# A change to a kernel

A Trainium2 kernel in raw Bass. Each change is traced through the code before it is run; then its result is given, and at the end why.

## The inputs

From the reference program:

~~~python
kernel_name = 'mk_gnn_resnorm_d4_gnn_r8_5fb842'
~~~

The reference program's inputs, by name, type and shape:

~~~text
x: float32 [12500, 64]
src: int32 [200000]
dst: int32 [200000]
edge_attr_16: float32 [200000, 16]
edge_attr_2: float32 [200000, 2]
L0_gnn_W_fc: float32 [64, 64]
L0_gnn_W_attn: float32 [1, 386]
L0_gnn_W_edge: float32 [2, 2]
L0_gnn_W_e2n: float32 [64, 2]
L0_gnn_W_m1: float32 [64, 64]
L0_gnn_W_m2: float32 [64, 64]
L2_gnn_W_att1: float32 [144, 144]
L2_gnn_b_att1: float32 [144]
L2_gnn_W_att2: float32 [1, 144]
L2_gnn_b_att2: float32 [1]
L2_gnn_W_lin: float32 [64, 64]
L2_gnn_b_lin: float32 [64]
L2_gnn_W_ih: float32 [192, 64]
L2_gnn_b_ih: float32 [192]
L2_gnn_W_hh: float32 [192, 64]
L2_gnn_b_hh: float32 [192]
L3_gnn_W: float32 [1, 128]
L3_gnn_b: float32 [1]
~~~

## The kernel

This version passes the check below. Parts that the changes do not touch are left out, as marked.

~~~python
from contextlib import ExitStack
import concourse.bass as bass
from concourse import mybir
F32 = mybir.dt.float32
BF16 = mybir.dt.bfloat16
I32 = mybir.dt.int32
ALU = mybir.AluOpType
ACT = mybir.ActivationFunctionType
AX = mybir.AxisListType.X
P = 128
NODES, D = 12500, 64
EDGES = 200000
NB = -(-NODES // P)
LASTN = NODES - (NB - 1) * P
EP, EK = 125, 1600
# ... lines 16 to 25 left out
HC = 16
HSTEPS = EK // HC
# ... lines 28 to 46 left out
    def done(self, s):
        return self.sem, (s + 1) * self.k + self.base
# ... lines 49 to 82 left out
def build(nc, A, out):
    V, PE, AC, GP = nc.vector, nc.tensor, nc.scalar, nc.gpsimd
    with ExitStack() as top:
# ... lines 86 to 100 left out
        node = {k: dram(f"node_{k}", (1 + N2,)) for k in "ds"}
# ... lines 102 to 109 left out
        banks = top.enter_context(nc.psum_tensor("banks", [P, 8 * 512], F32))
        ps = [banks[:, i * 512:(i + 1) * 512] for i in range(8)]
# ... lines 112 to 115 left out
        same = {k: marks[:, i, :] for i, k in enumerate("ds")}
        carry = {k: marks[:, 2 + i, :] for i, k in enumerate("ds")}
        base = sbt(top, "base", [P, W])
        node0 = {k: sbt(top, f"node0_{k}", [P, 1], I32) for k in "ds"}
        first_end = {k: sbt(top, f"first_end_{k}", [P, 1], I32) for k in "ds"}
        through = {k: sbt(top, f"through_{k}", [P, 1]) for k in "ds"}
        seed_at = {k: sbt(top, f"seed_at_{k}", [P, NB], I32) for k in "ds"}
        end_at = {k: sbt(top, f"end_at_{k}", [P, NB], I32) for k in "ds"}
# ... lines 124 to 126 left out
        e2_raw = sbt(top, "e2_raw", [P, E2 * EK])
        e2_all = e2_raw[0:EP, :].rearrange("p (k e) -> p k e", e=E2)
# ... lines 129 to 142 left out
        now, prior = work[:, 0:W], work[:, W:2 * W]
        powers = work[:].rearrange("p (v b t f) -> p v b t f", v=2, b=CHUNK, t=2)
        before = sbt(layer0, "before", [P, P])
# ... lines 146 to 160 left out
        keys = {k: sbt(setup, f"key_{k}", [EP, EK], I32) for k in "ds"}
        eid = sbt(setup, "eid", [EP, EK], I32)
# ... lines 163 to 171 left out
        for k in "sd":
            sorting[k] = dict(stage=sem(f"stage_{k}"), flipped=sem(f"flipped_{k}"), kept=sem(f"kept_{k}"),
# ... lines 174 to 250 left out
        def steps_between():
# ... lines 252 to 256 left out
            begun = i
            gaps = [n for n in range(LAST_MOVE) if n + 1 not in MOVES]
            rest, past = 2 * HSTEPS - i - IN_MOVE["d"] * len(MOVES), 0
            for n in range(LAST_MOVE):
                if n + 1 in MOVES:
                    table["d", n] = range(i, i + IN_MOVE["d"])
                else:
                    past += 1
                    upto = rest * past // len(gaps)
                    table["d", n] = range(i, i + upto - rest * (past - 1) // len(gaps))
                i = table["d", n].stop
            return table, begun
        STEPS_AT, BEGUN = steps_between()
        def between(o, n):
            return STEPS_AT.get((o, n), range(0))
        def sort_vector(dve, o, loads, meanwhile):
            s = sorting[o]
            n_words = 1 + E2 * bool(loads)
            for e in PLAN:
                n, k, j, side = e["n"], e["k"], e["j"], e["side"]
                if e["signs"] is not None:
                    V.tensor_scalar(key[1 - e["signs"]][:], key[e["signs"]][:], sign[:, 0:1], None,
                                    ALU.mult).then_inc(s["stage"], 1)
                    dve.wait_ge(s["stage"], e["ops"] - 1)
                if e["move"] is not None:
                    dve.wait_ge(s["kept"], (e["move"][0] + 1) * 4 * n_words)
                flipped = in_rows(j) and j == k - 1
                by_mask = loads and not flipped
                a, b = key[side][:], key[1 - side][:]
                ins, outs = pairs(a, k, j), pairs(b, k, j)
                if loads:
                    for (lo, hi, up), m in zip(ins, swap_views(k, j)):
                        if flipped:
                            ins_m = V.scalar_tensor_tensor(m, hi, -1.0, lo, ALU.mult, ALU.is_lt if up else ALU.is_gt)
                        else:
                            ins_m = V.tensor_tensor(m, lo, hi, ALU.is_gt if up else ALU.is_lt)
                for (lo, hi, up), (to_lo, to_hi, _) in zip(ins, outs if not by_mask else []):
                    for to, op in ((to_lo, ALU.min if up else ALU.max), (to_hi, ALU.max if up else ALU.min)):
                        if flipped:
                            ins_ = V.scalar_tensor_tensor(to, hi, -1.0, lo, ALU.mult, op)
                        else:
                            ins_ = V.tensor_tensor(to, lo, hi, op)
                if loads:
                    low = 1 << address_bit(j)
                    (ins_m if by_mask else ins_).then_inc(s["swap"], 1)
                    dve.wait_ge(s["swap"], n + 1)
                    if by_mask:
                        dve.wait_ge(s["copied"], copies_until(n) + 1)
                        key_was, key_to = (key[i].rearrange("p (x j l) -> p x j l", j=2, l=low) for i in (side, 1 - side))
                        for i in range(2):
                            V.copy_predicated(key_to[:, :, i, :], swap.rearrange("p (x l) -> p x l", l=low),
                                              key_was[:, :, 1 - i, :])
                    m = swap.rearrange("p (x l) -> p x l", l=low)[:, None, :, :].to_broadcast([P, E2, TC // 2 // low, low])
                    was, to = halves(loads[e["load_side"]], j), halves(loads[1 - e["load_side"]], j)
                    for i in range(2):
                        dve.wait_ge(s["copied"], copies_until(n + 1) - 1 + i)
                        ins_ = V.copy_predicated(to[i], m, was[1 - i])
                ins_.then_inc(s["stage"], 1)
                meanwhile(n)
                dve.wait_ge(s["stage"], e["ops"])
        side = 0
        for e in PLAN:
            e["load_from"] = side
            if e["move"] is not None:
                side ^= 1
            e["load_side"] = side
            side ^= 1
        LOAD_SORTED = side
        sorting["d"]["swap"] = sem("swap_d")
        def sort_tensor(pe, o, loads, meanwhile):
            s = sorting[o]
            n_words = 1 + E2 * bool(loads)
            used = 0
            for e in PLAN:
                if e["move"] is None:
                    for i in between(o, e["n"] - 1):
                        meanwhile(i)
                    continue
                i, want, side, ops = e["move"]
                pe.wait_ge(s["stage"], ops)
# ... lines 337 to 345 stand in the diff
                                a.rearrange("p (r c) -> p c r", c=TC // P)[:, f, :]
                            mm = PE.matmul(bank[:, c * P:(c + 1) * P], from_, ident[:], start=True, stop=True,
                                           is_transpose=True, skip_group_check=True)
                        mm.then_inc(s["flipped"], 1)
                        used += 1
                    steps = between(o, e["n"] - 1)
                    for i in steps[w:] if w == n_words - 1 else steps[w:w + 1]:
                        meanwhile(i)
            pe.wait_ge(s["kept"], used)
        def sort_scalar(act, o, loads):
            s = sorting[o]
            used = 0
            for e in PLAN:
                n, k, j = e["n"], e["k"], e["j"]
                if e["move"] is not None:
                    i, want, side, ops = e["move"]
                    for w, to in enumerate([key[1 - side]] + ([loads[1 - e["load_from"]][:, w, :] for w in range(E2)]
# ... lines 363 to 369 stand in the diff
                                bank = bank.rearrange("p (c r) -> p c r", r=P)
                            if w == 0 and want == "rows" and k < LEVELS:
                                ins = AC.activation(o_, bank, ACT.Copy, scale=sign[:, k - FREE:k - FREE + 1])
                            else:
                                ins = AC.copy(o_, bank)
                            ins.then_inc(s["kept"], 1)
                            used += 1
                if loads:
                    if e["move"] is not None:
                        act.wait_ge(s["kept"], used)
                    elif e["ops"] > 1:
                        act.wait_ge(s["stage"], e["ops"] - 1)
                    if not (in_rows(j) and j == k - 1):
                        AC.copy(key[1 - e["side"]][:], key[e["side"]][:]).then_inc(s["copied"], 1)
                    was, to = halves(loads[e["load_side"]], j), halves(loads[1 - e["load_side"]], j)
                    for i in range(2):
                        AC.copy(to[i], was[i]).then_inc(s["copied"], 1)
        ready = {k: sem(f"ready_{k}") for k in "ds"}
        make = Chain(sem("make"))
        def setup_gpsimd(pool):
            link = lambda ins: consts.link(pool, ins)
            link(GP.memset(zeros[:], 0.0))
            link(GP.iota(eid[:], [[1, EK]], base=0, channel_multiplier=EK))
            link(GP.iota(sign_i[:, 0:1], [[0, 1]], base=0, channel_multiplier=1))
            link(GP.memset(ones[:], 1.0))
            link(GP.affine_select(out=ident[:], in_=ones[:], compare_op=ALU.is_equal, fill=0.0, base=0,
                                  pattern=[[-1, P]], channel_multiplier=1))
            link(GP.affine_select(out=before[:], in_=ones[:], compare_op=ALU.is_gt, fill=0.0, base=0,
                                  pattern=[[1, P]], channel_multiplier=-1))
        N_CONSTS = 6
        N_ZERO = 2 * D + 2 + 4 + 2
        def setup_sync(sp):
            for k, a in (("s", "src"), ("d", "dst")):
                sp.dma_start(keys[k][:], A[a].rearrange("(p k) -> p k", p=EP)).then_inc(loaded, 16)
            weights_sync(sp)
            sp.dma_start(x_t, A["x_t"]).then_inc(w_loaded, 16)
            sp.dma_start(e2_all, A["e2"].rearrange("(p k) e -> p k e", p=EP)).then_inc(e2_in, 16)
            sp.dma_start(X[:, 0:NB - 1, :],
                         A["x"][0:(NB - 1) * P, :].rearrange("(b p) f -> p b f", p=P)).then_inc(x_loaded, 16)
            sp.wait_ge(padded, 1)
            sp.dma_start(X[0:LASTN, NB - 1, :], A["x"][(NB - 1) * P:, :]).then_inc(x_loaded, 16)
            sp.wait_ge(consts.sem, 1)
            z64 = seeds64[0:NQ, :].rearrange("(p c) f -> p (c f)", p=P)
            for i in range(2 * D):
                sp.dma_start(z64[:, i * (W // 2):(i + 1) * (W // 2)], zeros[:]).then_inc(zeroed, 16)
            z1 = seeds1[0:NQ, :].rearrange("(p c) f -> p (c f)", p=P)
            for i in range(2):
                sp.dma_start(z1[:, i * (W // 2):(i + 1) * (W // 2)], zeros[:, 0:W // 2]).then_inc(zeroed, 16)
            for l in range(4):
                sp.dma_start(sums[l][NQ:, :].rearrange("(p c) f -> p (c f)", p=P),
                             zeros[:, 0:2 * RW[l]]).then_inc(zeroed, 16)
            sp.wait_ge(minus, 1)
            for k in "ds":
                sp.dma_start(node[k][None, 0:1], sign[0:1, 7:8]).then_inc(zeroed, 16)
            sp.wait_ge(zs["kept"].sem, Z_GROUPS)
            sp.dma_start(table[0].rearrange("(b p) w -> p b w", p=P), Z).then_inc(stored, 16)
            sp.wait_ge(zeroed, 16 * N_ZERO)
            sp.wait_ge(stored, 16)
        minus = sem("minus")
        def signs_vector(dve):
            link = lambda ins: make.link(dve, ins)
            V.memset(X[:, NB - 1, :], 0.0).then_inc(padded, 1)
            dve.wait_ge(consts.sem, 3)
            for m in range(1, 7):
                link(V.tensor_scalar(sign_i[:, m:m + 1], sign_i[:, 0:1], m, 1, ALU.logical_shift_right,
                                     ALU.bitwise_and))
            link(V.tensor_scalar(sign_i[:, 0:1], sign_i[:, 0:1], 1, None, ALU.bitwise_and))
            link(V.tensor_scalar(sign[:, 0:7], sign_i[:, 0:7], -2.0, 1.0, ALU.mult, ALU.add))
            V.memset(sign[:, 7:8], -1.0).then_inc(minus, 1)
        def keys_s_vector(dve):
            link = lambda ins: make.link(dve, ins)
            a, b = key[0][0:EP, 0:EK].bitcast(I32), key[1][0:EP, 0:EK].bitcast(I32)
            link(V.memset(key[0][:].bitcast(I32), PAD_S))
            dve.wait_ge(loaded, 32)
            link(V.tensor_scalar(a, keys["s"][:], float(FOLD), 64.0, ALU.is_ge, ALU.mult))
            link(V.scalar_tensor_tensor(b, keys["s"][:], 32.0, a, ALU.add, ALU.add))
            link(V.scalar_tensor_tensor(a, b, EID_BITS, eid[:], ALU.logical_shift_left, ALU.bitwise_or))
            link(V.tensor_scalar(b, a, 31, -1, ALU.arith_shift_right, ALU.bitwise_xor))
            link(V.scalar_tensor_tensor(a, b, -2147483648, a, ALU.bitwise_or, ALU.bitwise_xor))
        def decode_s_vector(dve):
# ... lines 450 to 466 left out
        sorted_out = {k: sem(f"sorted_out_{k}") for k in "ds"}
        flags_in = {k: sem(f"flags_in_{k}") for k in "ds"}
# ... lines 469 to 491 left out
        def take_gpsimd(pool):
            pool.wait_ge(e_ids_in, 16)
            def one(s, r, u):
                if u % E_SAVE == 0 and later(s, RING):
                    pool.wait_ge(*e_saved[u // E_SAVE].done(r - 1))
                paced = BEGUN + s * (2 * HSTEPS - BEGUN) // ESTEPS
                pool.wait_ge(*hist["ds"[paced // HSTEPS]]["hot"].done(paced % HSTEPS))
# ... lines 499 to 515 left out
            for h in range(2):
                sp.wait_ge(*e_saved[h].done((ESAVES + 1 - h) // 2 - 1))
        nodes0 = ExitStack()
        digit = {k: work[0:EP, i * EK:(i + 1) * EK].bitcast(BF16).rearrange("p (j c) -> p j c", j=2)
                 for i, k in enumerate("ds")}
        digit_i = eid
        count_j = sbt(nodes0, "count_j", [P, P, HC], BF16)
        chain = Chain(sem("nodes0_chain"))
        link0 = lambda dve, ins: chain.link(dve, ins)
        iotas = sem("iotas")
        def iotas_gpsimd(pool):
            GP.iota(count_j[:], [[1, P], [0, HC]], base=0, channel_multiplier=0,
                    allow_small_or_imprecise_dtypes=True).then_inc(iotas, 1)
            GP.iota(node_no[:], [[P, NB]], base=0, channel_multiplier=1,
                    allow_small_or_imprecise_dtypes=True).then_inc(iotas, 1)
            GP.iota(p_no[:], [[0, 1]], base=0, channel_multiplier=W,
                    allow_small_or_imprecise_dtypes=True).then_inc(iotas, 1)
        def flags_sync(sp, k):
            if k == "s":
                sp.wait_ge(flags_free, 1)
            sp.dma_start(now, node[k][1:1 + NQ].rearrange("(p c) -> p c", p=P)).then_inc(flags_in[k], 16)
            sp.dma_start(prior, node[k][0:NQ].rearrange("(p c) -> p c", p=P)).then_inc(flags_in[k], 16)
        flags_free = sem("flags_free")
        def flags_vector(dve, k):
            link = lambda ins: link0(dve, ins)
            dve.wait_ge(flags_in[k], 32)
            link(V.tensor_tensor(same[k][:], now[:], prior[:], ALU.is_equal))
            link(V.tensor_copy(node0[k][:], now[:, 0:1]))
            link(V.tensor_scalar(carry[k][:], same[k][:], -1.0, CUT, ALU.add, ALU.mult))
            link(V.tensor_tensor_scan(now[:], same[k][:], ones[:, 0:1].to_broadcast([P, W]), 1.0, ALU.mult, ALU.mult))
            link(V.tensor_reduce(stat[:, 0:1], now[:], AX, ALU.add))
            link(V.tensor_scalar(through[k][:], stat[:, 0:1], float(W), None, ALU.is_equal))
            link(V.tensor_scalar(stat[:, 1:2], stat[:, 0:1], -1.0, 0.0, ALU.add, ALU.max))
            link(V.tensor_tensor(stat[:, 1:2], stat[:, 1:2], p_no[:], ALU.add))
            ins = V.tensor_copy(first_end[k][:], stat[:, 1:2])
            link(ins)
        def keys_d_vector(dve):
            link = lambda ins: make.link(dve, ins)
            a, b = key[0][0:EP, 0:EK].bitcast(I32), key[1][0:EP, 0:EK].bitcast(I32)
            link(V.memset(key[0][:].bitcast(I32), PAD_D))
            link(V.tensor_scalar(b, keys["d"][:], float(LOW_KEY), None, ALU.add))
            link(V.scalar_tensor_tensor(a, b, SRC_BITS, keys["s"][:], ALU.logical_shift_left, ALU.bitwise_or))
            dve.wait_ge(e2_in, 16)
            for w in range(E2):
                link(V.memset(load_e[0][:, w, :], 0.0))
                link(V.tensor_copy(load_e[0][0:EP, w, 0:EK], e2_all[:, :, w]))
            V.memset(stat[:, 6:7], 0).then_inc(paired, 1)
            dve.wait_ge(paired, 1)
        e2_in, paired = sem("e2_in"), sem("paired")
        def decode_d_vector(dve):
            link = lambda ins: make.link(dve, ins)
            a, b = key[SORTED][:].bitcast(I32), key[1 - SORTED][:].bitcast(I32)
            V.tensor_scalar(to_order(b), in_order(a), (1 << SRC_BITS) - 1, None, ALU.bitwise_and).then_inc(ready["d"], 1)
            dve.wait_ge(ready["d"], 1)
            link(V.tensor_scalar(a, a, SRC_BITS, None, ALU.logical_shift_right))
            V.tensor_scalar(to_order(work[:, 0:TC]), in_order(a), -float(LOW_KEY), None,
                            ALU.add).then_inc(ready["d"], 1)
        tidied = sem("tidied")
        def store_d_scalar(act):
            act.wait_ge(ready["d"], 1)
            act.dma_start(dsrc.rearrange("(p c) -> p c", p=P),
                          key[1 - SORTED][:].bitcast(I32)).then_inc(sorted_out["d"], 16)
            act.wait_ge(sorting["d"]["stage"], N_STAGES)
            AC.copy(load_e[1 - LOAD_SORTED].rearrange("p e (h c) -> p e h c", h=1 << ROW_TOP),
                    load_e[LOAD_SORTED].rearrange("p e (c h) -> p e h c", h=1 << ROW_TOP)).then_inc(tidied, 1)
            act.wait_ge(ready["d"], 2)
            act.dma_start(node["d"][1:].rearrange("(p c) -> p c", p=P), work[:, 0:TC]).then_inc(sorted_out["d"], 16)
            act.wait_ge(tidied, 1)
            for w in range(E2):
                act.dma_start(e_sorted[w].rearrange("(p c) -> p c", p=P),
                              load_e[1 - LOAD_SORTED][:, w, :]).then_inc(sorted_out["d"], 16)
            act.wait_ge(sorted_out["d"], 64)
        def e2_sync(sp):
            for w in range(E2):
                sp.dma_start(e2_d[:, w, :], e_sorted[w][0:NQ].rearrange("(p c) -> p c", p=P)).then_inc(e2_back, 16)
        e2_back = sem("e2_back")
        hist = {k: dict(hot=again("hist_hot", 2, HSTEPS), summed=again("hist_sum", 1, HSTEPS)) for k in "ds"}
        def digits_vector(dve, k):
            link = lambda ins: link0(dve, ins)
            link(V.tensor_scalar(digit_i[:], keys[k][:], P - 1, None, ALU.bitwise_and))
# ... lines 596 to 610 stand in the diff
            i = "ds".index(k)
            dve.wait_ge(*hist[k]["summed"].done(HSTEPS - 1))
            V.tensor_copy(degree[k], ps[i][:, 0:NB]).then_inc(degree_in, 1)
        def hist_tensor(pe):
            def one(i):
                k, s = "ds"[i // HSTEPS], i % HSTEPS
                pe.wait_ge(*hist[k]["hot"].done(s))
                for c in range(HC):
                    mm = PE.matmul(ps["ds".index(k)][:, 0:NB], hot[0][0:EP, i % HOTS, :, c], hot[1][0:EP, i % HOTS, 0:NB, c],
                                   start=s == 0 and c == 0, stop=True, skip_group_check=True)
                mm.then_inc(hist[k]["summed"].sem, 1)
            return one
        placed = {k: sem(f"placed_{k}") for k in "ds"}
        degree_in = sem("degree_in")
        def place_bank(k):
            return ps[0][:, P:3 * P] if k == "d" else ps[6][:, 0:2 * P]
        def places_tensor(pe, k):
            counts = place_bank(k)
            pe.wait_ge(degree_in, 1 + "ds".index(k))
            PE.matmul(counts[:, 0:NB], before[:], degree[k], start=True, stop=True)
            PE.matmul(counts[:, P:P + NB], ones[:], degree[k], start=True, stop=True).then_inc(placed[k], 1)
        def places_vector(dve, k):
            link = lambda ins: link0(dve, ins)
            dve.wait_ge(degree_in, 1 + "ds".index(k))
            dve.wait_ge(placed[k], 1)
            counts = place_bank(k)
            s, e, none = spot[:, 0, 0, :], spot[:, 0, 1, :], spot[:, 1, 0, :]
            both = spot[:, 0, :, :]
            f, r, g = spot[:, 2, :, :], spot[:, 3, :, :], spot[:, 4, :, :]
            tmp = spot[:, 5, 0, :]
            link(V.tensor_copy(tmp, counts[:, P:P + NB]))
            link(V.tensor_tensor_scan(s, tmp, ones[:, 0:1].to_broadcast([P, NB]), 0.0, ALU.add, ALU.mult))
            link(V.tensor_tensor(s, s, tmp, ALU.subtract))
            link(V.tensor_tensor(s, s, counts[:, 0:NB], ALU.add))
            link(V.scalar_tensor_tensor(e, degree[k], -1.0, s, ALU.add, ALU.add))
            link(V.tensor_scalar(none, degree[k], 0.0, None, ALU.is_equal))
            link(V.tensor_scalar(f, both, 1.0 / W, None, ALU.mult))
            link(V.tensor_copy(spot_i[:], f))
            link(V.tensor_copy(f, spot_i[:]))
            link(V.scalar_tensor_tensor(r, f, -float(W), both, ALU.mult, ALU.add))
            link(V.tensor_scalar(g, r, 0.0, None, ALU.is_lt))
            link(V.tensor_tensor(f, f, g, ALU.subtract))
            link(V.tensor_scalar(g, r, float(W), None, ALU.is_ge))
            link(V.tensor_tensor(f, f, g, ALU.add))
            link(V.tensor_tensor(tmp, f[:, 0, :], f[:, 1, :], ALU.not_equal))
            link(V.scalar_tensor_tensor(f[:, 1, :], f[:, 1, :], float(SPECIAL), e, ALU.add, ALU.subtract))
            link(V.tensor_tensor(tmp, tmp, f[:, 1, :], ALU.mult))
            link(V.tensor_tensor(e, e, tmp, ALU.add))
            link(V.tensor_scalar(tmp, e, -1.0, float(ZROW), ALU.mult, ALU.add))
            link(V.tensor_tensor(tmp, tmp, none, ALU.mult))
            link(V.tensor_tensor(e, e, tmp, ALU.add))
            link(V.tensor_copy(end_at[k][:], e))
            link(V.scalar_tensor_tensor(tmp, node_no[:], float(NQ), s, ALU.add, ALU.subtract))
            link(V.tensor_tensor(tmp, tmp, none, ALU.mult))
            link(V.tensor_tensor(s, s, tmp, ALU.add))
            link(V.tensor_copy(seed_at[k][:], s))
        HOTS, HOT = 3, P * HC // 2
        hot = [marks[:].rearrange("p i w -> p (i w)")[:, i * HOTS * HOT:(i + 1) * HOTS * HOT].bitcast(BF16)
               .rearrange("p (u n j) -> p u n j", u=HOTS, j=HC) for i in range(2)]
        z0 = ExitStack()
        x_t = part_of(2 * TC, NB // 2 * P)
        w_fc = sbt(z0, "w_fc", [D, 2, D])
        w_z = sbt(z0, "w_z", [P, TW])
        attn_cols = sbt(z0, "attn_cols", [D, 2 * K3])
        attn_edge = sbt(z0, "attn_edge", [E2, 1])
        w_edge = sbt(z0, "w_edge", [E2, E2])
        w_e2n_t = sbt(z0, "w_e2n_t", [E2, D])
        w_m = sbt(z0, "w_m", [D, 2, D])
        w_loaded = sem("w_loaded")
        weights = dict(made=sem("weights_made"), read=sem("weights_read"))
        zs = dict(made=Stage(sem("z_made"), 1), kept=Stage(sem("z_kept"), 1))
        near_made = sem("near_made")
        mean_summed, moment_summed, mean_spread, moment_spread = (
            sem(n) for n in ("mean_summed", "moment_summed", "mean_spread", "moment_spread"))
        mean_cut, moment_cut = sem("mean_cut"), sem("moment_cut")
        powers_of = {n: Stage(sem(f"powers_{n}"), 1) for n in ("dev", "square", "cube", "summed")}
        moments_in, roots_out = sem("moments_in"), sem("roots_out")
        stored = sem("stored")
        def weights_sync(sp):
            for to, a in ((w_fc[:, 0, :], "w_fc"), (w_fc[:, 1, :], "w_fc"), (w_z[0:D, 0:D], "w_fc_t"),
# ... lines 691 to 696 left out
        def weights_tensor(pe):
# ... lines 698 to 700 left out
            PE.matmul(w[:, 2:4], attn_edge[:].to_broadcast([E2, P]), w_edge[:], start=True, stop=True)
            for j in range(E2):
                PE.matmul(w[:, 4 + j * D:4 + (j + 1) * D], w_edge[:, j:j + 1].to_broadcast([E2, P]), w_e2n_t[:],
                          start=True, stop=True)
            for i, (m, v) in enumerate(MOMENT_OF):
                o = 4 + (E2 + i) * D
                mm = PE.matmul(w[:, o:o + D], attn_cols[:, v:v + 1].to_broadcast([D, P]), w_m[:, m, :], start=True,
# ... lines 708 to 719 left out
        def z_tensor(pe):
            pe.wait_ge(weights["read"], 4)
            for g in range(Z_GROUPS):
                if g >= 2:
                    pe.wait_ge(*zs["kept"].done(g - 2))
# ... lines 725 to 730 left out
        def z_scalar(act):
            for g in range(Z_GROUPS):
                act.wait_ge(*zs["made"].done(g))
                AC.copy(Z[:, g * Z_EACH:(g + 1) * Z_EACH, :],
                        ps[2 + g % 2][:, 0:Z_EACH * TW].rearrange("p (j f) -> p j f", f=TW)).then_inc(zs["kept"].sem, 1)
            act.wait_ge(zs["kept"].sem, Z_GROUPS)
            AC.copy(near_seed[:, :, None], Z[:, :, D + 1:D + 2]).then_inc(near_made, 1)
        def wide(a):
            return a[:, :, None].to_broadcast([P, NB, D])
# ... lines 740 to 746 left out
        def moments_vector(dve):
            link = lambda ins: link0(dve, ins)
# ... lines 749 to 755 left out
            def deviate(c):
# ... lines 757 to 759 left out
                V.tensor_tensor(powers[:, c % 2, :, 1, :], Z[:, g * CHUNK:(g + 1) * CHUNK, 0:D],
                                mean[:, i, None, :].to_broadcast([P, CHUNK, D]),
# ... lines 762 to 811 left out
        DEGREE_AT, PLACE_AT, SEAT_AT = HSTEPS + 6, HSTEPS + 8, HSTEPS + 14
        def first_hist_vector(dve):
            one = hist_vector(dve)
            def after(n):
                if n + 1 in MOVES and MOVES[n + 1][0] < BARE_MOVES:
                    digits_vector(dve, "ds"[MOVES[n + 1][0]])
# ... lines 818 to 900 left out
        tail = dict(turned=sem("tail_turned"), gaps=sem("tail_gaps"), factors=sem("tail_factors"),
                    first=sem("tail_first"), mixed=sem("tail_mixed"), back=sem("tail_back"), kept=sem("tail_kept"),
# ... lines 903 to 909 left out
        def edge_layer(l, k, kind, got, extra=None, first_do={}, node_stage=None):
            soft, gated = kind != "sum", kind == "gated"
            G = 7 if gated else 14
            STEPS = W // G
            R, M = RW[l], RW[l] - 1 if soft else RW[l]
# ... lines 915 to 919 left out
            with ExitStack() as ctx:
                buf = lambda n, shape, dt=F32: sbt(ctx, name(n), shape, dt)
                KR = RING if gated else 4
                kept = buf("kept", [P, KR, G, R])
# ... lines 924 to 965 left out
                S = dict(kept=st("kept", G + 1 if gated else 3 if soft else 2), factor=st("factor", 1))
# ... lines 967 to 1024 left out
                def edge_sync(sp):
# ... lines 1026 to 1039 left out
                    def load(s, r, u):
                        if later(s, RING):
                            sp.wait_ge(*done("message", s - RING))
                        sp.dma_start(slab[:, u, 0:G * RE], recs[:, bass.ds(s * (G * RE), G * RE)]
                                     ).then_inc(slab_in[u].sem, 16)
                        sp.dma_start(pair[:, u, :, D:2 * D], seeds[:, bass.ds(s * G, G), :]
                                     ).then_inc(slab_in[u].sem, 16)
                    def save(s, r, u):
                        sp.wait_ge(*done("kept", s))
                        sp.dma_start(to[:, bass.ds(s * G, G), :],
                                     kept[:, s % KR, :, :]).then_inc(saved[s % KR].sem, 16)
                    in_turn(STEPS, RING, [(0, load), (12, save)] if gated else [(0, save)])
                    sp.wait_ge(tail["kept"], layer)
# ... lines 1053 to 1055 left out
                def edge_vector(dve):
                    first_do.get("vector", nothing)(dve)
                    tl = lambda ins: tail_chain.link(dve, ins)
                    if gated:
                        cleared.link(dve, V.memset(kept[:, RING - 1, :, :], 0.0))
# ... lines 1061 to 1084 left out
                    cols = lambda s: bass.ds(s * G, G)
# ... lines 1086 to 1094 left out
                    def fill(g):
                        def one(s, r, u):
# ... lines 1097 to 1102 left out
                            go_on = runs_on[:, u, g:g + 1].bitcast(I32).to_broadcast([P, D])
# ... lines 1104 to 1129 left out
                    def running_max(s, r, u):
                        dve.wait_ge(*done("score", s))
                        if not gated and later(s, RING):
                            dve.wait_ge(*done("kept", s - RING))
# ... lines 1134 to 1149 left out
                    def make_message(s, r, u):
                        dve.wait_ge(*done("weight", s))
                        w = message[:, u, :, M - 1:M]
                        V.tensor_tensor(message[:, u, :, 0:D], rows_of(u), w.to_broadcast([P, G, D]),
                                        ALU.mult).then_inc(S["message"].sem, 1)
                    def weigh(h):
                        a, n = ((0, FH), (FH, D - FH))[h]
                        def one(s, r, u):
                            dve.wait_ge(*done("weight", s))
                            w = fresh[s % 2][1][:, M - 1 - FH:M - FH, 1:G + 1]
                            V.tensor_tensor(fresh[s % 2][h][:, 0:n, 1:G + 1],
                                            rows[:, u, :, a:a + n].rearrange("p g f -> p f g"),
                                            w.to_broadcast([P, n, G]), ALU.mult).then_inc(S["message"].sem, 1)
                        return one
                    def weigh_edges(s, r, u):
                        w = fresh[s % 2][1][:, M - 1 - FH:M - FH, 1:G + 1]
                        V.tensor_tensor(fresh[s % 2][1][:, D - FH:D - FH + E2, 1:G + 1],
                                        e2_d[:, :, cols(s)],
                                        w.to_broadcast([P, E2, G]), ALU.mult).then_inc(S["message"].sem, 1)
                    def total(h):
                        def one(s, r, u):
                            if h == 0:
                                dve.wait_ge(*done("message", s))
                                dve.wait_ge(*done("factor", s))
                                if later(s, 2):
                                    dve.wait_ge(*done("kept", s - 2))
# ... lines 1176 to 1190 left out
                    def add_sums(g):
                        def one(s, r, u):
                            kp = S["kept"]
# ... lines 1194 to 1200 left out
                            old = kept[:, u, g - 1, 0:M] if g else kept[:, prev(u), G - 1, 0:M]
                            V.scalar_tensor_tensor(kept[:, u, g, 0:M], old, factor[:, u, g:g + 1], message[:, u, g, :], ALU.mult,
                                                   ALU.add).then_inc(kp.sem, 1)
                        return one
                    def keep_best(s, r, u):
                        V.tensor_copy(kept[:, u, :, M:M + 1], after_(u)[:, :, None]).then_inc(S["kept"].sem, 1)
# ... lines 1207 to 1222 left out
                    dve.wait_ge(*done("kept", STEPS - 1))
# ... lines 1224 to 1255 left out
                    V.tensor_copy(special[:, 0:M], ps[1][:, 0:M]).then_inc(tail["kept"], 1)
# ... lines 1257 to 1259 left out
                def edge_tensor(pe):
# ... lines 1261 to 1287 left out
                    PE.transpose(ps[7][0:M, 0:P], kept[:, END, G - 1, 0:M], ident[:])
                    if soft:
                        PE.matmul(ps[7][0:M, P:2 * P], kept[:, END, G - 1, M:M + 1].to_broadcast([P, M]), ident[:],
                                  start=True, stop=True)
                    PE.matmul(ps[7][0:M, 2 * P:3 * P], through[k][:, 0:1].to_broadcast([P, M]), ident[:], start=True,
# ... lines 1293 to 1295 left out
                    if soft:
                        mm = PE.matmul(ps[0][0:M, P:2 * P], ends[:, M:M + 1].to_broadcast([P, M]), ident[:],
# ... lines 1298 to 1302 left out
                def edge_scalar(act):
                    def scan_weight(s, r, u):
# ... lines 1305 to 1311 left out
                        AC.activation(factor[:, s % 2, :, 1:G + 1], gaps[:, u, 0, None, :].to_broadcast([P, FH, G]),
                                      ACT.Exp).then_inc(S["factor"].sem, 1)
                    def take_rows(s, r, u):
                        if later(s, 2):
                            act.wait_ge(*done("totals", s - 2))
                        AC.copy(factor[:, s % 2, :, 1:G + 1],
                                same[k][:, None, bass.ds(s * G, G)].to_broadcast([P, FH, G])
# ... lines 1319 to 1325 left out
                    def keep(s, r, u):
                        if later(s, KR):
                            act.wait_ge(*saved[s % KR].done(s // KR - 1))
                        if soft:
                            AC.copy(kept[:, s % KR, :, M], best[:, u * G + 1:(u + 1) * G + 1]).then_inc(S["kept"].sem, 1)
                        for h, (a, n) in enumerate(half):
                            act.wait_ge(*S["totals"].part(s, h + 1))
                            AC.copy(kept[:, s % KR, :, a:a + n],
                                    totals[:, s % 2, h, 0:n, 1:G + 1].rearrange("p f g -> p g f")
                                    ).then_inc(S["kept"].sem, 1)
                    def weight(s, r, u):
                        act.wait_ge(*done("gaps", s))
                        if later(s, RING):
                            act.wait_ge(*done("kept", s - RING))
# ... lines 1340 to 1342 left out
                    def carry_runs(s, r, u):
                        if later(s, RING):
                            act.wait_ge(*done("filled", s - RING))
                        AC.copy(runs_on[:, u, :], same[k][:, bass.ds(s * G, G)]).then_inc(S["runs"].sem, 1)
# ... lines 1347 to 1413 left out
        row3 = lambda a: a[:, None, :].to_broadcast([P, NB, D])
        def normed_nodes(l, groups, combine, store, seeds=None):
            size = max(n for _, n in groups)
            def stage(buf, idle):
# ... lines 1418 to 1424 left out
                each = lambda a, n: a[:, :, None].to_broadcast([P, n, D])
# ... lines 1426 to 1469 left out
        def combine0(link, got, x, Y, over, n, T):
            row = lambda e: ps[1][:, None, 256 + e * D:256 + (e + 1) * D].to_broadcast([P, n, D])
            over_of(link, over, got[:, :, D + E2])
            link(V.tensor_tensor(Y, got[:, :, D:D + 1].to_broadcast([P, n, D]), row(0), ALU.mult))
            link(V.tensor_tensor(T, got[:, :, D + 1:D + 2].to_broadcast([P, n, D]), row(1), ALU.mult))
            link(V.tensor_tensor(Y, Y, T, ALU.add))
            link(V.tensor_tensor(Y, Y, got[:, :, 0:D], ALU.add))
            link(V.tensor_tensor(Y, Y, over[:, :, None].to_broadcast([P, n, D]), ALU.mult))
# ... lines 1478 to 1480 left out
        def combine3(link, got, x, Y, over, n, T):
            over_of(link, over, got[:, :, D])
            link(V.tensor_tensor(Y, got[:, :, 0:D], over[:, :, None].to_broadcast([P, n, D]), ALU.mult))
# ... lines 1484 to 1533 left out
        def gated_weights_sync(sp):
            for to, a in ((w_in[0:D, :], A["w_att1_t"][D + E16:, :]), (w_in[D:, :], A["w_att1_t"][0:D, :]),
                          (w_out[:], A["w_att2"].to_broadcast([P, H1])),
                          (b_out[:], A["b_att2"][None, :].to_broadcast([P, 1])),
# ... lines 1538 to 1540 left out
                          (w3[:].rearrange("p e f -> p (e f)"), A["w3"].to_broadcast([P, 2 * D])),
                          (b3[:], A["b3"][None, :].to_broadcast([P, 1]))):
# ... lines 1543 to 1556 left out
        def gated_weights_vector(dve):
# ... lines 1558 to 1569 left out
            for a, n in ((0, 2 * D), (2 * D, 2 * D), (4 * D, D)):
                link(V.tensor_copy(bias4[:, 4 * a:4 * (a + n)].rearrange("p (j f) -> p j f", j=4),
                                   bias[:, None, a:a + n].to_broadcast([1, 4, n])))
# ... lines 1573 to 1578 left out
        def gated_nodes(groups):
# ... lines 1580 to 1583 left out
            def stage(buf, idle):
                used = [0, 0]
                def within(i, n, w):
                    at = used[i]
                    used[i] += 2 * n * w
                    return idle[i][:, at:used[i]].rearrange("p (u n w) -> p u n w", u=2, w=w)
# ... lines 1590 to 1597 left out
                mixed, owned, turned, kept, made, gated, reset, tanh, new = (
                    of_part(n) for n in ("mixed", "owned", "turned", "kept", "made", "gated", "reset", "tanh", "new"))
# ... lines 1600 to 1602 left out
                ways = lambda bank, w: [ps[bank + v][:, 0:J * w].rearrange("p (j f) -> p j f", f=w) for v in range(2)]
                both, hidden_in, message_in = ways(0, 2 * D), ways(2, 2 * D), ways(4, D)
                each = lambda a, n: a[:, :, None].to_broadcast([P, n, D])
# ... lines 1606 to 1612 left out
                def vector(dve, got, ended):
# ... lines 1614 to 1661 left out
                    def finish(b, *_):
# ... lines 1663 to 1672 left out
                        for i, to in ((0, Z3[:, v, 0:n, D]), (1, near)):
                            link(V.tensor_tensor(sq[:, v, 0:n, :], x, w3[:, None, i, :].to_broadcast([P, n, D]), ALU.mult))
# ... lines 1675 to 1678 left out
                def scalar(act):
# ... lines 1680 to 1684 left out
                    def keep(b, *_):
# ... lines 1686 to 1689 left out
                        AC.copy(two_t[:, u, 0:n * P], ps[6 + u][:, 0:n * P]).then_inc(kept.sem, 1)
# ... lines 1691 to 1723 left out
                def tensor(pe):
                    def turn(b, *_):
# ... lines 1726 to 1728 left out
                        if b >= 2:
                            pe.wait_ge(*kept.done(b - 2))
# ... lines 1731 to 1733 left out
                    def project(b, *_):
                        g, v, a, n, o, u = of(b)
                        pe.wait_ge(*kept.done(b))
# ... lines 1737 to 1805 left out
~~~

## The check

Each version is built for the chip and then run in the instruction-level simulator with its race detector on. The run must end, and the outputs must be finite and agree with the reference within bounds. A version can fail by a data race, a semaphore race, a deadlock, NaN or inf, wrong values, a read of memory that it has not written, or a refusal by the build. The simulator fills memory that was never written with NaN and refuses most reads of bytes that still belong to an earlier tile. The race detector takes semaphore waits and drains, with what follows from them, as order. Queue order serves between TensorE's matmuls and transposes, except in the row-tile case below; on another engine it does not order a compute instruction's write after an earlier compute instruction's read, whatever the distance. It also counts as data races, when nothing orders them, two engines on one PSUM bank and 32-partition quadrant, reads included; two matmuls from different row tiles of one tiling mode into one bank and quadrant; and two Pool instructions in which different Q7 cores both read or both write the same 16 partitions, the cores being counted from each operand's start partition. A wait on an engine's compute instruction covers its earlier compute instructions. Most reads of SBUF or PSUM bytes last written under another tensor's name are refused, padding included.

## Change 1, to the kernel above

~~~diff
--- before.py
+++ after.py
@@ -337,9 +337,9 @@
                 words = [key[side]] + ([loads[e["load_from"]][:, w, :] for w in range(E2)] if loads else [])
                 for w, a in enumerate(words):
                     for q in range(4):
-                        bank = ps[4 + used % 4]
-                        if used >= 4:
-                            pe.wait_ge(s["kept"], used - 3)
+                        bank = ps[5 + used % 3]
+                        if used >= 3:
+                            pe.wait_ge(s["kept"], used - 2)
                         for c in range(4):
                             f = 4 * q + c
                             from_ = a[:, f * P:(f + 1) * P] if want == "columns" else \
@@ -363,7 +363,7 @@
                                                               if loads else [])):
                         for q in range(4):
                             act.wait_ge(s["flipped"], used + 1)
-                            bank = ps[4 + used % 4]
+                            bank = ps[5 + used % 3]
                             o_ = to[:, q * 512:(q + 1) * 512]
                             if want == "columns":
                                 o_ = to.rearrange("p (r c) -> p c r", c=TC // P)[:, 4 * q:4 * q + 4, :]
@@ -596,15 +596,23 @@
             link(V.tensor_copy(digit[k][:, 0, :], digit_i[:]))
             link(V.tensor_scalar(digit_i[:], keys[k][:], 7, None, ALU.logical_shift_right))
             link(V.tensor_copy(digit[k][:, 1, :], digit_i[:]))
+        HELD = 16
+        held = ps[4][0:EP, :].rearrange("p (j c) -> p j c", j=2)
         def hist_vector(dve):
             def one(i):
                 k, s = "ds"[i // HSTEPS], i % HSTEPS
                 h, summed = hist[k]["hot"], hist[k]["summed"]
+                if s % HELD == 0 or i == BEGUN:
+                    a = s // HELD * HELD * HC
+                    n = min(HELD * HC, EK - a)
+                    if i:
+                        dve.wait_ge(*hist["ds"[(i - 1) // HSTEPS]]["hot"].done((i - 1) % HSTEPS))
+                    link0(dve, V.tensor_copy(held[:, :, 0:n], digit[k][:, :, a:a + n]))
                 if i >= HOTS:
                     dve.wait_ge(*(summed.done(s - HOTS) if s >= HOTS else hist["d"]["summed"].done(i - HOTS)))
                 for j, n in ((0, P), (1, NB)):
                     V.tensor_tensor(hot[j][0:EP, i % HOTS, 0:n, :], count_j[0:EP, 0:n, :],
-                                    digit[k][:, j, None, s * HC:(s + 1) * HC].to_broadcast([EP, n, HC]),
+                                    held[:, j, None, s % HELD * HC:(s % HELD + 1) * HC].to_broadcast([EP, n, HC]),
                                     ALU.is_equal).then_inc(h.sem, 1)
             return one
         def degree_vector(dve, k):
~~~

### Trace

1. Hunks in order.
 - `sort_tensor`: the transpose bank goes from `ps[4 + used % 4]` to `ps[5 + used % 3]`. The reuse wait goes from `used - 3` at `used >= 4` to `used - 2` at `used >= 3`. Touches banks 5 to 7 and `s["kept"]`.
 - `sort_scalar`: the same bank formula for the reader, with `s["flipped"]`.
 - `hist_vector`: new `held`, a view of bank 4 over 125 partitions, shape [125, 2, 256] fp32. It is loaded from `digit[k]` every 16 steps and at `i == BEGUN`, through `link0`.
 - The `tensor_tensor` input `digit[k][:, j, None, ...]` becomes `held[:, j, None, ...]`.

2. Bank rotation, writer side. Groups 0, 1, 2 use banks 5, 6, 7 with no wait. Group 3 returns to bank 5 and waits `kept >= 1`; group 0's copy is the first `ins.then_inc(s["kept"], 1)`. Group 4 waits 2 for bank 6. Middle trip: group 16 uses bank 5+1=6, last held by group 13, whose copy is the 14th; `used - 2` = 14. The general case is group u-3, increment u-2, so the threshold is exact. All increments of `kept` are on ACT, one per group.

3. Reader side. Group u waits `flipped >= u+1` and reads `ps[5 + used % 3]`, with `used` advancing once per group on both engines across moves. PE makes its 4 words × 4 quarters in the same order as ACT. Is a bank shared while PE writes? PE at group u touches bank 5+u%3, while ACT may be on u-1 or u-2, which are the other two banks. Group u-3 is complete by the wait. No conflict.

4. Does the shallower rotation deadlock? With `n_words` = 1 or 3, PE now needs one ACT copy before the fourth quarter of the first word. ACT's move branch waits only on `flipped`, so group 0 goes as soon as PE increments to 1. ACT reaches that branch after the copies of the previous entry, which wait on `stage` and `kept` values already implied by `pe.wait_ge(s["stage"], ops)` or earlier. DVE waits on `kept` only for whole moves, `(e["move"][0] + 1) * 4 * n_words`, unchanged. The hist steps that PE runs after word w need `hot` from DVE, and DVE issues those in `meanwhile(n)` before its `kept` wait. No new edge points from ACT back to PE's later work, so no cycle.

5. Shapes of `held`. One bank is 512 fp32 columns, and `j=2` gives c=256 = HELD·HC = 16·16. HSTEPS = 1600/16 = 100. Loads fall at s = 0, 16, 32, 48, 64, 80, 96. At s=96, a=1536 and n=min(256, 64)=64. Steps 96 to 99 read columns 0:16 through 48:64, all written. At s=50, the block loaded at 48 started at column 768; `s % 16` = 2 gives held columns 32:48, that is digit columns 800:816 = 50·16. Values are right.

6. The `i == BEGUN` load. Suppose BEGUN is 37 for illustration: a = 37//16·256 = 512, a reload of the whole block, and s%16 = 5 reads columns 80:96, that is 592:608 = 37·16. Correct for any BEGUN. `table["d", n]` starts from `begun = i`, so the first step of the second sort is exactly that one. The steps run contiguously on one engine in order, so no load is skipped. At i=100, `k` becomes "s", s=0 and a fresh load occurs, so no "d" digits are left over.

7. Write of `held` over earlier reads on VectorE. The race rules do not let queue order cover a write after a read. Before each load with i > 0, `dve.wait_ge(*hist["ds"[(i - 1) // HSTEPS]]["hot"].done((i - 1) % HSTEPS))` stands. `again("hist_hot", 2, HSTEPS)` with `(s + 1) * self.k + self.base` demands both comparisons of step i-1, and a wait covers earlier instructions of that engine. At i=100 the index is "d", step 99, as it must be. Closed by that wait.

8. Read of `held` after its write. The Trainium skill's VectorE page warns that the drain does not make a same-engine read after write safe. The copy goes through `link0`, the same chain that orders `digit_i` from `tensor_scalar` into the following `tensor_copy` in `digits_vector`. The body of `Chain` is left out, but the dependent links show that it waits for each instruction. `digit[k]` was itself written through that chain. The new chain increments are on the same engine and are counted where the code emits them.

9. Legality. Is a bf16 to PSUM copy allowed? The skill's PSUM page requires 4-byte writes from VectorE; `banks` is F32, so `held` is fp32 and each element owns a word. The comparison has `count_j` in SBUF and `held` in PSUM, one PSUM tensor input, within the limit of one stated there. A step-0 broadcast of a PSUM view is ordinary for this engine; `combine0` has `ps[1][:, None, ...]` with `to_broadcast`. Both operands start at partition 0. Digits of at most 127 are exact in both dtypes, so `is_equal` gives the same one-hot.

10. Freshness of `digit`. A load reads up to 256 columns ahead. `digits_vector` fills all 1600 columns of both halves before the first step of its key, since it writes `digit[k][:, 0, :]` and `[:, 1, :]` whole. Loads read earlier than the old per-step reads did, except for the BEGUN block's few columns before s·HC. For these to be wrong, something would have to overwrite only those; the remaining columns of the same rows were still needed by the old code.

11. Other users of bank 4. During both sorts bank 4 belonged to the transposes, so printed users running beside them keep off it: `hist_tensor` has banks 0 and 1, `z_scalar` 2 and 3, `place_bank` 0 or 6. After the change no transpose touches bank 4, so only VectorE does while steps run. Later PE writers follow `pe.wait_ge(*hist[k]["hot"].done(s))`, which covers the last reads. The bank of `weights_tensor` and any user of bank 4 between the sorts are in lines left out. If one overwrites the contents there, the BEGUN reload restores them; its ordering with the reload cannot be read.

12. Does the extra DVE wait hang? It waits on VectorE's own issued increments, so it always completes. The later `summed` wait needs PE steps i-3, as before. GpSimd's pacing on `hot` sees the same counts.

13. Weighing. The rotation is exact, the loads cover every column read, and the new hazards on bank 4 have waits. The riskiest new access is the reload of `held` over columns just read, closed by the `hot` wait of step i-1; the remaining doubt is an unseen owner of bank 4 around the two sorts. The forecast is that the version passes.

Verdict before the run: it passes the check (chance of passing: 77 in 100).

### Result

The version passed the check. It also gave the right result on a Trainium2 chip.

## Why change 1 passed

A near version failed with a data race:

~~~text
RaceCondition: Single-core race (core 0)
WRITE(banks) without proper synchronization with prior op READ(banks) which is DVE instruction #1080, but this WRITE is only synchronized with DVE instructions through #1075.
Prior Instruction I-9314 : DVE TensorTensor wait:S[hist_sum]>=75 out=[dt.bfloat16@marks_set+4096:[[12544, 125], [1, 2048]]] in=[dt.bfloat16@count_j_set:[[2048, 125], [1, 2048]], dt.float32@banks_set+2256:[[4096, 125], [0, 128], [1, 16]]] op=AluOpType.is_equal  update:S[hist_hot]++1
Current Instruction I-9322 : DVE TensorCopy out=[dt.float32@banks_set+2048:[[4096, 125], [1, 512]]] in=[dt.bfloat16@work_set+1280:[[7168, 125], [1600, 2], [1, 256]]]  update:S[nodes0_chain]++1
~~~

From that version to this one:

~~~diff
--- before.py
+++ after.py
@@ -606,4 +606,6 @@
                     a = s // HELD * HELD * HC
                     n = min(HELD * HC, EK - a)
+                    if i:
+                        dve.wait_ge(*hist["ds"[(i - 1) // HSTEPS]]["hot"].done((i - 1) % HSTEPS))
                     link0(dve, V.tensor_copy(held[:, :, 0:n], digit[k][:, :, a:a + n]))
                 if i >= HOTS:
~~~

The weakest place is the refill of `held`: one bank-4 buffer that VectorE's comparisons read for 16 steps and VectorE's own copy then overwrites. The check's rule decides it: outside TensorE, queue order does not order a compute instruction's write after an earlier compute instruction's read. The passing version waits on `hist["ds"[(i - 1) // HSTEPS]]["hot"].done((i - 1) % HSTEPS)` before the copy. Both comparisons of a step increment `hot`, and a wait covers the engine's earlier instructions, so every read of the old block is finished.

The near version lacks exactly those two lines. Its message names the pair. The write to `banks_set+2048` (8 banks of 512, so bank 4) reads `work_set+1280`, that is a = 5·256, the load at s = 80. The prior read is I-9314 at `banks_set+2256`, 208 = 13·16 columns in, with `hist_sum`>=75. That is `summed.done(74)` if `base` is 0, hence s = 77, and 77 % 16 = 13.

Step 79's `summed` wait reaches only step 76, through TensorE's wait on `hot`. That fits an order ending at #1075 while step 77 begins at #1080. The load stands ahead of its own `summed` wait, so steps 77 to 79 were uncovered.

The three-bank rotation holds too: `used - 2` is the count of the copy that freed the bank.

The trace in hindsight. Step 7 decided it: it named the refill over read columns and the `hot` wait, which the near version's message confirms. Step 3 is false at "4 words × 4 quarters": with `loads` there are 1 + E2 words, and E2 = 2 follows from `sorted_out["d"]` waiting for 64 (four stores of 16), so 3 words and 12 groups, or 1 word and 4. The order of groups it argued still holds. Step 8 rested on the left-out body of `Chain`, step 10 partly on the left-out rest of `first_hist_vector`, whose printed part calls `digits_vector`, and step 11 on the unseen bank of `weights_tensor`. The pass settles for the simulator that nothing races on or spoils bank 4 there; the chip run gave the right result.

To carry over. When per-step reads are replaced by a buffer that the same VectorE queue refills, find the wait that covers the last read of the old contents before the refill. A backpressure wait that lags several steps, such as `summed` at three, does not cover the newest reads.
